# A change to a kernel

A Trainium2 kernel in raw Bass. Each change is traced through the code before it is run; then its result is given, and at the end why.

## The inputs

The reference program's inputs, by name, type and shape:

~~~text
dense_ctx: float32 [2048, 16]
ids: int32 [2048, 50]
tbl_0: float32 [125000, 16]
tbl_1: float32 [1000, 16]
tbl_2: float32 [125000, 16]
tbl_3: float32 [1000, 16]
tbl_4: float32 [125000, 16]
tbl_5: float32 [1000, 16]
tbl_6: float32 [1000, 16]
tbl_7: float32 [1000, 16]
tbl_8: float32 [1250, 16]
tbl_9: float32 [125000, 16]
tbl_10: float32 [125000, 16]
tbl_11: float32 [1250, 16]
tbl_12: float32 [12500, 16]
tbl_13: float32 [125000, 16]
tbl_14: float32 [1000, 16]
tbl_15: float32 [125000, 16]
tbl_16: float32 [1250, 16]
tbl_17: float32 [1000, 16]
tbl_18: float32 [125000, 16]
tbl_19: float32 [1250, 16]
tbl_20: float32 [1000, 16]
tbl_21: float32 [125000, 16]
tbl_22: float32 [1000, 16]
tbl_23: float32 [1250, 16]
tbl_24: float32 [125000, 16]
tbl_25: float32 [1250, 16]
tbl_26: float32 [12500, 16]
tbl_27: float32 [12500, 16]
tbl_28: float32 [12500, 16]
tbl_29: float32 [1000, 16]
tbl_30: float32 [1250, 16]
tbl_31: float32 [125000, 16]
tbl_32: float32 [125000, 16]
tbl_33: float32 [1000, 16]
tbl_34: float32 [12500, 16]
tbl_35: float32 [1250, 16]
tbl_36: float32 [1000, 16]
tbl_37: float32 [1250, 16]
tbl_38: float32 [1000, 16]
tbl_39: float32 [125000, 16]
tbl_40: float32 [1000, 16]
tbl_41: float32 [125000, 16]
tbl_42: float32 [1250, 16]
tbl_43: float32 [1250, 16]
tbl_44: float32 [1000, 16]
tbl_45: float32 [12500, 16]
tbl_46: float32 [12500, 16]
tbl_47: float32 [1250, 16]
tbl_48: float32 [1000, 16]
tbl_49: float32 [1250, 16]
W_top1: float32 [1241, 512]
b_top1: float32 [512]
W_top2: float32 [512, 256]
b_top2: float32 [256]
W_top3: float32 [256, 1]
~~~

## The kernel

This version passes the check below.

~~~python
from contextlib import ExitStack
import numpy as np
import concourse.bass as bass
from concourse import mybir
F32 = mybir.dt.float32
F16 = mybir.dt.float16
I32 = mybir.dt.int32
U32 = mybir.dt.uint32
ALU = mybir.AluOpType
ACT = mybir.ActivationFunctionType
B = 2048
DIM = 16
NF = 50
ND = 16
TILE = 128
TPC = 4
CHUNK = TILE * TPC
NCH = B // CHUNK
NTILES = B // TILE
Q = 4
SPQ = TILE // Q
HALF = SPQ // 2
TWO = 2
NP = Q // TWO
STEP = 64
COLS = TILE // TWO
EVACS = 4
SCALE = 16.0
ROWS = [125000, 1000, 125000, 1000, 125000, 1000, 1000, 1000, 1250, 125000, 125000, 1250, 12500,
        125000, 1000, 125000, 1250, 1000, 125000, 1250, 1000, 125000, 1000, 1250, 125000, 1250,
        12500, 12500, 12500, 1000, 1250, 125000, 125000, 1000, 12500, 1250, 1000, 1250, 1000,
        125000, 1000, 125000, 1250, 1250, 1000, 12500, 12500, 1250, 1000, 1250]
SMALL_SIZES = (1000, 1250)
SMALL = [f for size in SMALL_SIZES for f in range(NF) if ROWS[f] == size]
BIG = [f for f in range(NF) if ROWS[f] not in SMALL_SIZES]
FIELD = SMALL + BIG
NS, NB = len(SMALL), len(BIG)
TP = 125
KS = [ROWS[f] // TP for f in SMALL]
KOFF = [sum(KS[:j]) for j in range(NS)]
KSUM = sum(KS)
KMAX = max(KS)
GRP = 4
NG = -(-NS // GRP)
PR = 2
SLICES = [KS[q * GRP] // PR for q in range(NG)]
SOFF = [sum(SLICES[:q]) for q in range(NG + 1)]
NSL = SOFF[NG]
RING = 6
assert NSL % RING == 0 and all(KS[j] == PR * SLICES[j // GRP] for j in range(NS))
WSCALE = 64.0
ZSCALE = 16.0
JJ = NF // 2
JS = NS // 2
WORDS = 2 * DIM
ST = 11
TOP = 5
PIECES = []
_p = 0
for _g in range(4):
    _r = ST * _g + TOP + 1
    PIECES.append((_r, NF - _r, ST * _g, ST, _p, 0))
    _p += NF - _r
TOP_P = _p
for _g in range(5):
    PIECES.append((ST * _g + 1, TOP, ST * _g, TOP, TOP_P + TOP * (_g // 2), TOP * (_g % 2)))
DENSE_P = TOP_P + 3 * TOP
DENSE_R = 2
DENSE_K = ND // DENSE_R
KP = DENSE_P + DENSE_R
NCOL = NF - 1
HID1, HID2 = 512, 256
N1, N2 = HID1 // 128, HID2 // 128
PLOADS = 4
PB = [sum(KS[:min(NS, i * GRP * NG // PLOADS)]) for i in range(PLOADS + 1)]
ALL_SLICES = [(q, k) for q in range(NG) for k in range(SLICES[q])]
SPREAD = ((0, 0, 1, 2, 1, 2, 1, 2),) * (TPC - 1) + ((0, 0, 2, 2, 3, 2, 0, 0),)
PER_SLOT = NSL // TPC
EARLY = 4
assert all(sum(s) == PER_SLOT for s in SPREAD)
def slices_of(t, g):
    first = t * PER_SLOT + sum(SPREAD[t][:g])
    return ALL_SLICES[first:first + SPREAD[t][g]]
IDS_AHEAD = 3
LOAD_TURN = NG - IDS_AHEAD
IDS_BUFS = 4
IDS_COLS = NCH * NS * CHUNK // 128
MOVES = ((0, 1), (2, 3), (4, 5), (6, 7), (), (), (), ())
PIECE_INC = 16 * TWO * len(PIECES)
GATHER_INC = 16 * NB
FEED = 5
L2_STEP, L3_STEP = 6, 7
L1_MM = N1 * ST * 3
PART_ENDS = ((L1_MM // 2 - 1) * FEED // L1_MM, FEED - 1)
GRAM_CREDIT = 2 * EVACS
EVAC_CREDIT = 2
MLP_CREDIT = 8
MLPE_CREDIT = 4
HOT_CREDIT = RING
Z_CREDIT = 2
OH_CREDIT = 1
def tables_of(q):
    return range(q * GRP, min(NS, (q + 1) * GRP))
def build(nc, small, big, ids_small, ids_sample, ids_big, dense, w1, b1, w2, b2, w3, y):
    ctx = ExitStack()
    with ctx:
        def sb(name, shape, dt):
            return ctx.enter_context(nc.sbuf_tensor(name, shape, dt))
        def sem(name):
            return ctx.enter_context(nc.semaphore(name))
        ids16_dram = nc.dram_tensor("ids16_dram", (NCH * NS, CHUNK), F16).ap()
        parts = sb("parts", [128, KSUM, 2, DIM], F16)
        w1_sb = sb("w1_sb", [128, ST, 2, HID1], F16)
        w2_sb = sb("w2_sb", [128, N1, HID2], F32)
        w3_sb = sb("w3_sb", [128, N2, 128], F32)
        w3_in = sb("w3_in", [128, N2], F32)
        b1_sb = sb("b1_sb", [128, N1], F32)
        b2_sb = sb("b2_sb", [128, N2], F32)
        rows = sb("rows", [128, len(SMALL_SIZES), KMAX // PR], F32)
        odd = sb("odd", [128, TPC, NS], I32)
        ids_bc = sb("ids_bc", [128, IDS_BUFS, GRP, CHUNK], F16)
        onehot = sb("onehot", [128, RING, GRP, CHUNK], F16)
        looked = sb("looked", [128, NG, 2, TPC, 2, PR, WORDS], F16)
        gidx = sb("gidx", [128, NTILES, NB], I32)
        emb = sb("emb", [128, TPC, NB, DIM], F32)
        split = sb("split", [128, TPC, JJ, 3, DIM, 2], F16)
        TLEN = SPQ * NF
        turned = sb("turned", [128, 2, TLEN + 80], F16)
        turned2 = sb("turned2", [128, 2, TLEN + 80], F16)
        diag = sb("diag", [128, 2, HALF, Q, STEP], F16)
        gram = sb("gram", [128, 2, NCOL * COLS], F32)
        z_both = sb("z_both", [128, 2, 2 * ST * TILE], F32)
        z = z_both[:, 0, :].rearrange("p (i k b) -> p i k b", i=2, b=TILE)
        z_parts = z_both[:, 1, :].bitcast(F16).rearrange("p (i s k b) -> p i s k b", i=2, s=2, b=TILE)
        h1 = sb("h1", [128, N1, TILE], F32)
        h2 = sb("h2", [128, N2, TILE], F32)
        y_sb = sb("y_sb", [1, 2, TILE], F32)
        stage = gram[:, :, :].rearrange("p a n -> p (a n)")
        w1_f32 = z_both[:, :, :].rearrange("p a n -> p (a n)").rearrange("p (k n) -> p k n", n=HID1)
        small_f32 = stage[:, 0:KSUM * DIM].rearrange("p (k d) -> p k d", d=DIM)
        after = KSUM * DIM
        ids_i32 = stage[:, after:after + IDS_COLS].bitcast(I32)
        pair_i32 = stage[:, after + IDS_COLS:after + 2 * IDS_COLS].bitcast(I32)
        ids16 = stage[:, after + 2 * IDS_COLS:after + 2 * IDS_COLS + IDS_COLS // 2].bitcast(F16)
        gram_ps = [ctx.enter_context(nc.psum_tensor(f"gram_ps{i}", [128, 2, 512], F32)) for i in range(2)]
        look_ps = ctx.enter_context(nc.psum_tensor("look_ps", [128, 2, 512], F32))
        start_banks = (look_ps, gram_ps[0])
        mlp_ps = [ctx.enter_context(nc.psum_tensor(f"mlp_ps{i}", [128, N1, TILE], F32)) for i in range(2)]
        ids_in = sem("ids_in")
        sample_in = sem("sample_in")
        small_in = [sem(f"small_in{i}") for i in range(PLOADS)]
        pairs_made = sem("pairs_made")
        ids_cast = sem("ids_cast")
        ids_saved = sem("ids_saved")
        odd_made = sem("odd_made")
        weights_in = sem("weights_in")
        rows_made = sem("rows_made")
        cleared = sem("cleared")
        hi_made = sem("hi_made")
        parts_ready = sem("parts_ready")
        gidx_first = sem("gidx_first")
        gidx_rest = sem("gidx_rest")
        gathered = [sem(f"gathered{t}") for t in range(TPC)]
        emb_read = sem("emb_read")
        ids_bc_in = [sem(f"ids_bc_in{i}") for i in range(IDS_BUFS)]
        onehot_ready = sem("onehot_ready")
        onehot_used = sem("onehot_used")
        looked_ready = sem("looked_ready")
        picks_begun = sem("picks_begun")
        picked = sem("picked")
        moved = sem("moved")
        dve_step = sem("dve_step")
        turned_ready = sem("turned_ready")
        diag_ready = sem("diag_ready")
        gram_done = sem("gram_done")
        gram_copied = sem("gram_copied")
        w1_hi = sem("w1_hi")
        w1_lo = sem("w1_lo")
        w1_ready = sem("w1_ready")
        z_hi = sem("z_hi")
        z_split = sem("z_split")
        packed = [sem(f"packed{h}") for h in range(2)]
        packs_begun = sem("packs_begun")
        dense_in = [sem(f"dense_in{i}") for i in range(2)]
        mlp_done = sem("mlp_done")
        mlp_copied = sem("mlp_copied")
        y_out = [sem(f"y_out{i}") for i in range(2)]
        def piece_of(piece, t, a):
            r0, nr, c0, ncol, p0, k0 = piece
            return (z[p0:p0 + nr, t % 2, k0:k0 + ncol, a * COLS:(a + 1) * COLS],
                    gram[a * STEP + r0:a * STEP + r0 + nr, t % 2, c0 * COLS:(c0 + ncol) * COLS]
                    .rearrange("p (j b) -> p j b", b=COLS))
        block = ctx.enter_context(nc.Block())
        @block.sync
        def _(sp):
            def load_ids_bc(n, q):
                src = ids_of(n, q)
                if q >= IDS_BUFS:
                    sp.wait_ge(onehot_ready, n * NSL + SOFF[q - IDS_BUFS + 1])
                else:
                    sp.wait_ge(onehot_ready, n * NSL + (SOFF[NG + q - IDS_BUFS + 1] - NSL))
                put_ids_bc(src, q)
            def ids_of(n, q):
                cnt = len(tables_of(q))
                return ids16_dram[bass.ds(n * NS + q * GRP, cnt), :].unsqueeze(0).broadcast_to([128, cnt, CHUNK])
            def put_ids_bc(src, q):
                sp.dma_start(ids_bc[:, q % IDS_BUFS, 0:len(tables_of(q)), :], src)\
                  .then_inc(ids_bc_in[q % IDS_BUFS], 16)
            def load_sample_ids(n, first=False):
                src = ids_sample[bass.ds(n, 1), :, :, :].rearrange("a p t f -> (a p) t f")
                if not first:
                    sp.wait_ge(picked, n * NG)
                sp.dma_start(odd[:, :, :], src).then_inc(sample_in, 16)
            def pack(c, t, sides=range(TWO)):
                sp.wait_ge(z_split, c * TPC + (t - 1 + Z_CREDIT))
                sp.sem_inc(packs_begun, 1)
                sp.wait_ge(gram_copied, c * (EVACS * TPC) + (EVACS * t + EVACS + EVAC_CREDIT))
                for a in sides:
                    for piece in PIECES:
                        out, src = piece_of(piece, t, a)
                        sp.dma_start(out, src).then_inc(packed[t % 2], 16)
                sp.dma_start(z[DENSE_P:KP, t % 2, 0:DENSE_K, :],
                             dense[:, :, bass.ds(c * CHUNK + t * TILE, TILE)]).then_inc(dense_in[t % 2], 16)
            def half_slot(c, i, before, load, last=False):
                if i == 0 and not last:
                    load_sample_ids(c + 1)
                if load:
                    if i < LOAD_TURN:
                        load_ids_bc(c + 1, i + IDS_AHEAD)
                    else:
                        load_ids_bc(c + 2, i - LOAD_TURN)
                if i % 2 == 1 and (before or i >= 2):
                    pack(c, i // 2 - 1)
            sp.dma_start(ids_i32, ids_small).then_inc(ids_in, 16)
            sp.dma_start(small_f32[:, 0:PB[1], :], small[:, 0:PB[1], :]).then_inc(small_in[0], 16)
            sp.wait_ge(ids_cast, 1)
            sp.dma_start(ids16_dram.rearrange("r s -> (r s)").rearrange("(p n) -> p n", p=128), ids16).then_inc(ids_saved, 16)
            sp.wait_ge(ids_saved, 16)
            for q in range(IDS_BUFS):
                put_ids_bc(ids_of(0, q), q)
                if q + 1 < PLOADS:
                    sp.dma_start(small_f32[:, PB[q + 1]:PB[q + 2], :], small[:, PB[q + 1]:PB[q + 2], :])\
                      .then_inc(small_in[q + 1], 16)
            load_sample_ids(0, first=True)
            for s, d in ((w1_f32, w1), (w2_sb[:, :, :], w2), (b1_sb[:, :], b1), (b2_sb[:, :], b2),
                         (w3_in[:, :], w3)):
                sp.dma_start(s, d).then_inc(weights_in, 16)
            for i in range(2):
                sp.sem_inc(packed[i], PIECE_INC)
            for q in range(IDS_BUFS, NG):
                load_ids_bc(0, q)
            for q in range(IDS_AHEAD):
                load_ids_bc(1, q)
            for i in range(LOAD_TURN):
                if i == 2:
                    sp.wait_ge(w1_ready, 1)
                half_slot(0, i, False, True)
            with sp.Fori(0, NCH - 2) as c:
                for i in range(LOAD_TURN, 2 * TPC):
                    half_slot(c, i, True, True)
                for i in range(LOAD_TURN):
                    half_slot(c + 1, i, True, True)
            for i in range(LOAD_TURN, 2 * TPC):
                half_slot(NCH - 2, i, True, False)
            for i in range(2 * TPC):
                half_slot(NCH - 1, i, True, False, last=True)
            pack(NCH - 1, TPC - 1, (0,))
        @block.gpsimd
        def _(pool):
            def gathers(t):
                if t >= TPC:
                    pool.wait_ge(emb_read, t + 1 - TPC)
                for f in range(NB):
                    pool.indirect_dma_start(
                        emb[:, t % TPC, f, :], None, big[f],
                        bass.IndirectOffsetOnAxis(ap=gidx[:, t, f:f + 1], axis=0)).then_inc(gathered[t % TPC], 16)
            for s in range(len(SMALL_SIZES)):
                k = SMALL_SIZES[s] // TP // PR
                last = nc.gpsimd.iota(rows[0:TP, s, 0:k], [[1, k]], base=0, channel_multiplier=k,
                                      allow_small_or_imprecise_dtypes=True)
            last.then_inc(rows_made, 1)
            pool.wait_ge(gidx_first, 16)
            gathers(0)
            pool.wait_ge(gidx_rest, 16)
            for t in range(1, NTILES):
                gathers(t)
        @block.vector
        def _(dve):
            def compare(n, q, k):
                if k == 0:
                    dve.wait_ge(ids_bc_in[q % IDS_BUFS], n * (16 * NG // IDS_BUFS) + 16 * (q // IDS_BUFS + 1))
                dve.wait_ge(onehot_used, n * NSL + (SOFF[q] + k + 1 - RING + HOT_CREDIT))
                cnt = len(tables_of(q))
                size = SMALL_SIZES.index(ROWS[SMALL[q * GRP]])
                nc.vector.tensor_scalar(onehot[0:TP, (SOFF[q] + k) % RING, 0:cnt, :],
                                        ids_bc[0:TP, q % IDS_BUFS, 0:cnt, :],
                                        rows[0:TP, size, k:k + 1], None, ALU.is_equal).then_inc(onehot_ready, 1)
            def pick(n, q):
                if q == 0:
                    dve.wait_ge(odd_made, n + 1)
                dve.wait_ge(looked_ready, n * NG + (q + 1 + OH_CREDIT))
                cnt = len(tables_of(q))
                dve.sem_inc(picks_begun, 1)
                for h in range(-(-cnt // 2)):
                    na = min(2, cnt - 2 * h)
                    both = looked[:, q, h, :, 0:na, :, :].bitcast(U32)
                    first = q * GRP + 2 * h
                    mask = odd[:, :, first:first + na].unsqueeze(3)\
                        .broadcast_to([128, TPC, na, WORDS // 2])
                    last = nc.vector.copy_predicated(both[:, :, :, 0, :], mask, both[:, :, :, 1, :])
                last.then_inc(picked, 1)
            def find_odd(n):
                dve.wait_ge(sample_in, n * 16 + 16)
                nc.vector.tensor_scalar(odd[:, :, :], odd[:, :, :], 1, None, ALU.bitwise_and).then_inc(odd_made, 1)
            def compare_and_pick(n, s):
                if s == RING:
                    find_odd(n)
                q, k = ALL_SLICES[s]
                compare(n, q, k)
                if s - RING in SOFF[1:]:
                    pick(n, SOFF.index(s - RING) - 1)
            def split_products(c, t):
                dve.wait_ge(z_hi, c * TPC + (t + 1))
                nc.vector.scalar_tensor_tensor(z_parts[0:KP, t % 2, 1, :, :], z[0:KP, t % 2, :, :], ZSCALE,
                                               z_parts[0:KP, t % 2, 0, :, :], ALU.mult, ALU.subtract)\
                    .then_inc(z_split, 1)
            STEPS = 3
            def split_rows(c, t):
                dve.wait_ge(gathered[t], c * GATHER_INC + GATHER_INC)
                def of_parity(a):
                    j0 = JS + 1 - a
                    e = emb[:, t, 1 - a:NB:2, :]
                    return e, split[:, t, j0:JJ, 0, :, a], split[:, t, j0:JJ, 1, :, a]
                for a in range(2):
                    e, hi, lo = of_parity(a)
                    nc.vector.tensor_scalar(hi, e, SCALE, None, ALU.mult).then_inc(dve_step, 1)
                dve.wait_ge(dve_step, c * (STEPS * TPC) + (STEPS * t + 2))
                e, hi, lo = of_parity(0)
                nc.vector.scalar_tensor_tensor(lo, e, SCALE, hi, ALU.mult, ALU.subtract)
                e, hi, lo = of_parity(1)
                nc.vector.scalar_tensor_tensor(lo, e, SCALE, hi, ALU.mult, ALU.subtract).then_inc(emb_read, 1)
                if t == 0:
                    dve.wait_ge(moved, c + 1)
                    nc.vector.tensor_copy(
                        split[:, :, 0:JS, 2, :, :].rearrange("p t j d a -> p t j (d a)"),
                        split[:, :, 0:JS, 0, :, :].rearrange("p t j d a -> p t j (d a)"))
                nc.vector.tensor_copy(
                    split[:, t, JS:JJ, 2, :, :].rearrange("p j d a -> p j (d a)"),
                    split[:, t, JS:JJ, 0, :, :].rearrange("p j d a -> p j (d a)")).then_inc(dve_step, 1)
            def turn(c, t):
                dve.wait_ge(dve_step, c * (STEPS * TPC) + (STEPS * t + 3))
                dve.wait_ge(gram_done, c * (EVACS * TPC) + (EVACS * t + GRAM_CREDIT - EVACS))
                src = split[:, t, :, :, :, :].rearrange("p j s d a -> p j (s d a)").bitcast(U32)
                for buf, w0 in ((turned, 0), (turned2, DIM)):
                    out = buf[:, t % 2, 0:TLEN].bitcast(U32).rearrange("p (b j) -> p j b", j=JJ)
                    nc.vector.transpose(out, src[:, :, w0:w0 + WORDS]).then_inc(turned_ready, 1)
            def set_out(c, t, h):
                if h == 0:
                    dve.wait_ge(turned_ready, c * (2 * TPC) + (2 * t + 2))
                dve.wait_ge(gram_done, c * (EVACS * TPC) + (EVACS * t + EVACS // 2 * (h - 1) + GRAM_CREDIT))
                for r in range(Q):
                    p = slice(32 * r, 32 * r + 32)
                    last = nc.vector.tensor_copy(
                        diag[p, h, :, r, 0:NF].bitcast(U32),
                        turned[p, t % 2, h * HALF * NF:(h + 1) * HALF * NF].bitcast(U32)
                        .rearrange("p (b j) -> p b j", j=JJ))
                last.then_inc(diag_ready, 1)
            def slot(c, t, before, more):
                mine = range(t * PER_SLOT, (t + 1) * PER_SLOT)
                if more:
                    for s in mine[:EARLY]:
                        compare_and_pick(c + 1, s)
                if before or t >= 1:
                    set_out(c, t - 1, 1)
                if more:
                    for s in mine[EARLY:]:
                        compare_and_pick(c + 1, s)
                else:
                    split_products(c, t - 2)
                split_rows(c, t)
                turn(c, t)
                set_out(c, t, 0)
                if more and (before or t >= 2):
                    split_products(c, t - 2)
                if more and t == TPC - 1:
                    for q in range(NG):
                        if SOFF[q + 1] + RING >= NSL:
                            pick(c + 1, q)
            dve.sem_inc(z_split, Z_CREDIT)
            nc.vector.memset(w3_sb[:, :, :], 0.0)
            nc.vector.memset(turned[:, :, TLEN:], 0.0)
            nc.vector.memset(turned2[:, :, TLEN:], 0.0)
            dve.wait_ge(ids_in, 16)
            nc.vector.tensor_scalar(pair_i32, ids_i32, 1, None, ALU.logical_shift_right).then_inc(pairs_made, 1)
            dve.wait_ge(pairs_made, 1)
            nc.vector.tensor_copy(ids16, pair_i32).then_inc(ids_cast, 1)
            nc.vector.memset(diag[:, :, :, :, :], 0.0).then_inc(cleared, 1)
            dve.wait_ge(rows_made, 1)
            for s in range(NSL):
                i = SOFF.index(s) * PLOADS // NG if s in SOFF and SOFF.index(s) * PLOADS % NG == 0 else None
                if i is not None:
                    dve.wait_ge(hi_made, i + 1)
                    piece = slice(PB[i], PB[i + 1])
                    nc.vector.scalar_tensor_tensor(parts[0:TP, piece, 1, :], small_f32[0:TP, piece, :], SCALE,
                                                   parts[0:TP, piece, 0, :], ALU.mult, ALU.subtract)\
                        .then_inc(parts_ready, 1)
                compare_and_pick(0, s)
            for q in range(NG):
                if SOFF[q + 1] + RING >= NSL:
                    pick(0, q)
            for t in range(TPC):
                slot(0, t, False, True)
                if t == 0:
                    dve.wait_ge(w1_hi, NG // 2)
                    nc.vector.tensor_copy(w3_sb[:, :, 0], w3_in[:, :])
                    nc.vector.scalar_tensor_tensor(w1_sb[0:KP, :, 1, :], w1_f32[0:KP], WSCALE, w1_sb[0:KP, :, 0, :],
                                                   ALU.mult, ALU.subtract).then_inc(w1_lo, 1)
                    dve.wait_ge(w1_lo, 1)
                    nc.vector.memset(z[96:128, :, TOP:, :], 0.0).then_inc(w1_ready, 1)
            with dve.Fori(1, NCH - 1) as c:
                for t in range(TPC):
                    slot(c, t, True, True)
            for t in range(TPC):
                slot(NCH - 1, t, True, False)
            set_out(NCH - 1, TPC - 1, 1)
            split_products(NCH - 1, TPC - 2)
            split_products(NCH - 1, TPC - 1)
        @block.tensor
        def _(pe):
            def look_up(n, q, k, banks=(look_ps,)):
                if k == 0 and q + 1 >= len(banks):
                    pe.wait_ge(looked_ready, n * NG + (q + 1 - len(banks) + OH_CREDIT))
                pe.wait_ge(onehot_ready, n * NSL + (SOFF[q] + k + 1))
                js = tables_of(q)
                width = PR * WORDS
                for j in js:
                    first = j % 2 == 0
                    for t in range(TPC):
                        at = (t * 2 + j % 2) * width
                        last = nc.tensor.matmul(
                            banks[q % len(banks)][:, j % GRP // 2, at:at + width],
                            onehot[0:TP, (SOFF[q] + k) % RING, j % GRP, t * TILE:(t + 1) * TILE],
                            parts[0:TP, KOFF[j] + PR * k:KOFF[j] + PR * (k + 1), :, :].rearrange("p i s d -> p (i s d)"),
                            start=(k == 0 and first and t == 0),
                            stop=(k == SLICES[q] - 1), skip_group_check=True)
                last.then_inc(onehot_used, 1)
            def dots(c, t, g):
                if g % 4 == 0:
                    pe.wait_ge(diag_ready, c * (2 * TPC) + (2 * t + g // 4 + 1))
                if g % 2 == 0:
                    pe.wait_ge(gram_copied, c * (EVACS * TPC) + (EVACS * t + g // 2 + EVAC_CREDIT - 1))
                for i in range(4):
                    b = 4 * g + i
                    for q in range(NP):
                        at = (NP * i + q) * NF
                        o = gram_ps[g // 2 % 2][:, g % 2, at:at + NF]
                        two = diag[:, g // 4, b % HALF, TWO * q:TWO * (q + 1), :].rearrange("p r n -> p (r n)")
                        nc.tensor.matmul(o, two, turned[:, t % 2, b * NF:(b + 1) * NF], start=True, stop=False)
                        last = nc.tensor.matmul(o, two, turned2[:, t % 2, b * NF:(b + 1) * NF],
                                                start=False, stop=True)
                if g % 2 == 1:
                    last.then_inc(gram_done, 1)
            def first_layer(c, t, i):
                n, k = i // (3 * ST), i // 3 % ST
                w, x = ((0, 0), (0, 1), (1, 0))[i % 3]
                return nc.tensor.matmul(mlp_ps[n // 2][:, n % 2, :], w1_sb[0:KP, k, w, n * 128:(n + 1) * 128],
                                        z_parts[0:KP, t % 2, x, k, :], start=(k == 0 and w + x == 0),
                                        stop=(k == ST - 1 and w == 1))
            def mlp(c, t, g):
                if g < FEED:
                    if g == 0:
                        pe.wait_ge(z_split, c * TPC + (t + 1 + Z_CREDIT))
                    for i in range(g * L1_MM // FEED, (g + 1) * L1_MM // FEED):
                        part = i // (L1_MM // 2)
                        if i % (L1_MM // 2) == 0:
                            pe.wait_ge(mlp_copied, c * (4 * TPC) + (4 * t + part - 1 + MLPE_CREDIT))
                        last = first_layer(c, t, i)
                        if (i + 1) % (L1_MM // 2) == 0:
                            last.then_inc(mlp_done, 1)
                elif g == L2_STEP:
                    for part in range(2):
                        pe.wait_ge(mlp_copied, c * (4 * TPC) + (4 * t + part + 1 + MLPE_CREDIT))
                        for n in (2 * part, 2 * part + 1):
                            for o in range(N2):
                                last = nc.tensor.matmul(mlp_ps[0][:, o, :],
                                                        w2_sb[:, n, o * 128:(o + 1) * 128], h1[:, n, :],
                                                        start=(n == 0 and o == 0), stop=(n == N1 - 1),
                                                        skip_group_check=True)
                    last.then_inc(mlp_done, 1)
                elif g == L3_STEP:
                    pe.wait_ge(mlp_copied, c * (4 * TPC) + (4 * t + 3 + MLPE_CREDIT))
                    for o in range(N2):
                        last = nc.tensor.matmul(mlp_ps[1][:, 0, :], w3_sb[:, o, :], h2[:, o, :],
                                                start=(o == 0), stop=(o == N2 - 1))
                    last.then_inc(mlp_done, 1)
            def slot(c, t, before, more):
                for g in range(8):
                    if before or t >= 1:
                        dots(c, t - 1, g)
                    if before or t >= 3:
                        mlp(c, t - 3, g)
                    if more:
                        for q, k in slices_of(t, g):
                            look_up(c + 1, q, k)
            pe.sem_inc(gram_done, GRAM_CREDIT)
            pe.sem_inc(mlp_done, MLP_CREDIT)
            pe.sem_inc(onehot_used, HOT_CREDIT)
            pe.wait_ge(cleared, 1)
            for q in range(NG):
                pe.wait_ge(parts_ready, q * PLOADS // NG + 1)
                for k in range(SLICES[q]):
                    look_up(0, q, k, banks=start_banks)
            for t in range(TPC):
                if t == TPC - 1:
                    pe.wait_ge(weights_in, 16 * 5)
                    pe.wait_ge(w1_ready, 1)
                slot(0, t, False, True)
            with pe.Fori(1, NCH - 1) as c:
                for t in range(TPC):
                    slot(c, t, True, True)
            c, t = NCH - 1, TPC - 1
            slot(c, 0, True, False)
            for g in range(L3_STEP):
                mlp(c, -2, g)
            for i in range(TPC):
                for g in range(8):
                    dots(c, i, g)
                    if g == 1:
                        mlp(c, i - 2, L3_STEP)
                for g in range(L3_STEP):
                    mlp(c, i - 1, g)
            mlp(c, t - 1, L3_STEP)
            for g in (*range(FEED), L2_STEP, L3_STEP):
                mlp(c, t, g)
        @block.scalar
        def _(act):
            def copy_dots(c, t, e):
                if e == 0:
                    act.wait_ge(packed[t % 2], c * (TPC // 2 * PIECE_INC) + PIECE_INC * (t // 2 + 1))
                act.wait_ge(gram_done, c * (EVACS * TPC) + (EVACS * t + e + 1 + GRAM_CREDIT))
                rows_used = STEP + NF
                src = gram_ps[e % 2][0:rows_used, :, 0:4 * NP * NF]\
                    .rearrange("p k (b j) -> p j k b", j=NF)[:, 0:NCOL]
                n = COLS // EVACS
                out = gram[0:rows_used, t % 2, :].rearrange("p (j b) -> p j b", b=COLS)[:, :, e * n:(e + 1) * n]\
                    .rearrange("p j (k b) -> p j k b", k=2)
                nc.scalar.activation(out, src, ACT.Copy, scale=1.0 / (SCALE * SCALE)).then_inc(gram_copied, 1)
            def copy_lookups(n, q, first=False, banks=(look_ps,)):
                if q == 0 and not first:
                    act.wait_ge(moved, n)
                act.wait_ge(onehot_used, n * NSL + (SOFF[q + 1] + HOT_CREDIT))
                cnt = len(tables_of(q))
                bank = banks[q % len(banks)]
                if cnt == GRP:
                    src = bank[:, :, :]
                    out = looked[:, q, :, :, :, :, :].rearrange("p h t a i w -> p h (t a i w)")
                else:
                    src = bank[:, 0, :].rearrange("p (t w) -> p t w", t=TPC)[:, :, 0:PR * WORDS]
                    out = looked[:, q, 0, :, 0, :, :].rearrange("p t i w -> p t (i w)")
                nc.scalar.activation(out, src, ACT.Copy).then_inc(looked_ready, 1)
            def move(n, q, first=False):
                act.wait_ge(picked, n * NG + (q + 1))
                if q == 0 and not first:
                    act.wait_ge(turned_ready, n * (2 * TPC))
                cnt = len(tables_of(q))
                for h in range(-(-cnt // 2)):
                    j = (q * GRP) // 2 + h
                    na = min(2, cnt - 2 * h)
                    last = nc.scalar.activation(
                        split[:, :, j, 0:2, :, 0:na].rearrange("p t s d a -> p t (s d) a"),
                        looked[:, q, h, :, 0:na, 0, :].rearrange("p t a w -> p t w a"), ACT.Copy)
                if q == NG - 1:
                    last.then_inc(moved, 1)
            def split_products(c, t):
                act.wait_ge(packed[t % 2], c * (TPC // 2 * PIECE_INC) + PIECE_INC * (t // 2 + 2))
                act.wait_ge(dense_in[t % 2], c * (16 * TPC // 2) + 16 * (t // 2 + 1))
                act.wait_ge(mlp_done, c * (4 * TPC) + (4 * (t - 2) + 2 + MLP_CREDIT))
                nc.scalar.activation(z_parts[0:KP, t % 2, 0, :, :], z[0:KP, t % 2, :, :], ACT.Copy, scale=ZSCALE)\
                    .then_inc(z_hi, 1)
            def copy_mlp(c, t, g):
                done = c * (4 * TPC) + (4 * t + MLP_CREDIT)
                if g in PART_ENDS:
                    part = PART_ENDS.index(g)
                    act.wait_ge(mlp_done, done + (part + 1))
                    for n in (2 * part, 2 * part + 1):
                        ins = nc.scalar.activation(h1[:, n, :], mlp_ps[part][:, n % 2, :], ACT.Relu, bias=b1_sb[:, n:n + 1],
                                                   scale=1.0 / (WSCALE * ZSCALE))
                    ins.then_inc(mlp_copied, 1)
                elif g == L2_STEP:
                    act.wait_ge(mlp_done, done + 3)
                    for o in range(N2):
                        ins = nc.scalar.activation(h2[:, o, :], mlp_ps[0][:, o, :],
                                                   ACT.Relu, bias=b2_sb[:, o:o + 1])
                    ins.then_inc(mlp_copied, 1)
                elif g == L3_STEP:
                    act.wait_ge(mlp_done, done + 4)
                    act.wait_ge(y_out[t % 2], c * (16 * TPC // 2) + (16 * (t // 2) + 16))
                    nc.scalar.activation(y_sb[0:1, t % 2, :].rearrange("p (q a b) -> p a b q", q=NP, a=TWO),
                                         mlp_ps[1][0:1, 0, :].rearrange("p (a b q) -> p a b q", q=NP, a=TWO),
                                         ACT.Copy).then_inc(mlp_copied, 1)
                    act.wait_ge(mlp_copied, c * (4 * TPC) + (4 * t + 4 + MLPE_CREDIT))
                    act.dma_start(y[:, bass.ds(c * CHUNK + t * TILE, TILE)], y_sb[0:1, t % 2, :])\
                        .then_inc(y_out[t % 2], 16)
            def slot(c, t, before, more):
                for g in range(8):
                    if g % 2 == 1 and (before or t >= 1):
                        copy_dots(c, t - 1, g // 2)
                    if before or t >= 3:
                        copy_mlp(c, t - 3, g)
                    if more:
                        for q, k in slices_of(t, g):
                            if k == SLICES[q] - 1:
                                copy_lookups(c + 1, q)
                    if before and t == 0:
                        for q in MOVES[g]:
                            move(c, q)
                    if g == 4 and (before or t >= 2):
                        split_products(c, t - 2)
            act.dma_start(gidx[:, 0, :], ids_big[:, 0, :]).then_inc(gidx_first, 16)
            act.dma_start(gidx[:, 1:, :], ids_big[:, 1:, :]).then_inc(gidx_rest, 16)
            act.sem_inc(gram_copied, EVAC_CREDIT)
            act.sem_inc(mlp_copied, MLPE_CREDIT)
            act.sem_inc(looked_ready, OH_CREDIT)
            for i in range(2):
                act.sem_inc(y_out[i], 16)
            for i in range(PLOADS):
                act.wait_ge(small_in[i], 16)
                piece = slice(PB[i], PB[i + 1])
                nc.scalar.activation(parts[0:TP, piece, 0, :], small_f32[0:TP, piece, :], ACT.Copy, scale=SCALE)\
                    .then_inc(hi_made, 1)
            for q in range(NG):
                copy_lookups(0, q, first=True, banks=start_banks)
                if q >= 2:
                    move(0, q - 2, first=True)
                if q >= NG // 2:
                    if q == NG // 2:
                        act.wait_ge(weights_in, 16 * 5)
                    i = q - NG // 2
                    ks = slice(i * ST // (NG // 2), (i + 1) * ST // (NG // 2))
                    nc.scalar.activation(w1_sb[0:KP, ks, 0, :], w1_f32[0:KP, ks, :], ACT.Copy, scale=WSCALE)\
                        .then_inc(w1_hi, 1)
            for q in (NG - 2, NG - 1):
                move(0, q, first=True)
            act.wait_ge(parts_ready, PLOADS)
            act.wait_ge(ids_saved, 16)
            for t in range(TPC):
                slot(0, t, False, True)
            with act.Fori(1, NCH - 1) as c:
                for t in range(TPC):
                    slot(c, t, True, True)
            c, t = NCH - 1, TPC - 1
            slot(c, 0, True, False)
            for g in range(L3_STEP):
                copy_mlp(c, -2, g)
            for i in range(TPC):
                split_products(c, i - 1)
                for g in range(8):
                    if g % 2 == 1:
                        copy_dots(c, i, g // 2)
                    if g == 1:
                        copy_mlp(c, i - 2, L3_STEP)
                if i == t:
                    act.wait_ge(z_split, c * TPC + (t - 1 + Z_CREDIT))
                    act.wait_ge(gram_copied, c * (EVACS * TPC) + (EVACS * t + EVACS + EVAC_CREDIT))
                    for piece in PIECES:
                        out, src = piece_of(piece, t, 1)
                        act.dma_start(out, src).then_inc(packed[t % 2], 16)
                for g in range(L3_STEP):
                    copy_mlp(c, i - 1, g)
            copy_mlp(c, t - 1, L3_STEP)
            split_products(c, t)
            for g in range(8):
                copy_mlp(c, t, g)
            for i in range(2):
                act.wait_ge(y_out[i], 16 * (NTILES // 2 + 1))
def pair_rows():
    zero = NF * (NF - 1) // 2 + ND
    at = np.full((KP, ST), zero)
    seen = 0
    for r0, nr, c0, ncol, p0, k0 in PIECES:
        for r in range(nr):
            for k in range(ncol):
                if c0 + k < r0 + r:
                    i, j = sorted((FIELD[c0 + k], FIELD[r0 + r]))
                    at[p0 + r, k0 + k] = i * (2 * NF - i - 1) // 2 + j - i - 1
                    seen += 1
    assert seen == NF * (NF - 1) // 2
    for d in range(ND):
        at[DENSE_P + d // DENSE_K, d % DENSE_K] = NF * (NF - 1) // 2 + d
    return at
def kernel(**inputs):
    import concourse.bacc as bacc
    from concourse.bass_utils import run_bass_kernel_spmd
    a = {k: np.asarray(v) for k, v in inputs.items()}
    ids = a["ids"]
    small = np.concatenate([a[f"tbl_{f}"].reshape(TP, -1) for f in SMALL], axis=1).reshape(TP, KSUM, DIM)
    small = np.concatenate([small, np.zeros((128 - TP, KSUM, DIM), np.float32)])
    at = pair_rows()
    at = np.concatenate([at, np.full((128 - KP, ST), at.max())])
    w1 = np.concatenate([a["W_top1"], np.zeros((1, HID1), np.float32)])[at]
    dense = a["dense_ctx"].reshape(B // TILE, NP, TWO, SPQ, ND).transpose(4, 0, 2, 3, 1).reshape(DENSE_R, DENSE_K, B)
    by_chunk = ids[:, SMALL].reshape(NCH, CHUNK, NS).transpose(0, 2, 1).reshape(NCH * NS, CHUNK)
    arrays = {
        "small": small,
        "ids_small": by_chunk.reshape(128, IDS_COLS),
        "ids_sample": ids[:, SMALL].reshape(NCH, TPC, TILE, NS).transpose(0, 2, 1, 3),
        "ids_big": ids[:, BIG].reshape(NTILES, TILE, NB).transpose(1, 0, 2),
        "dense": dense,
        "w1": w1,
        "b1": a["b_top1"].reshape(N1, 128).T,
        "w2": a["W_top2"].reshape(N1, 128, HID2).transpose(1, 0, 2),
        "b2": a["b_top2"].reshape(N2, 128).T,
        "w3": a["W_top3"].reshape(N2, 128).T,
    }
    for f in BIG:
        arrays[f"tbl_{f}"] = a[f"tbl_{f}"]
    arrays = {k: np.ascontiguousarray(v) for k, v in arrays.items()}
    nc = bacc.Bacc("TRN2", target_bir_lowering=False, num_devices=1)
    ap = {k: nc.dram_tensor(k, v.shape, mybir.dt.from_np(v.dtype), kind="ExternalInput").ap()
          for k, v in arrays.items()}
    y = nc.dram_tensor("y", (1, B), F32, kind="ExternalOutput").ap()
    build(nc, ap["small"], [ap[f"tbl_{f}"] for f in BIG], ap["ids_small"], ap["ids_sample"], ap["ids_big"], ap["dense"],
          ap["w1"], ap["b1"], ap["w2"], ap["b2"], ap["w3"], y)
    r = run_bass_kernel_spmd(nc, [arrays], core_ids=[0])
    return r.results[0]["y"].reshape(B, 1)
~~~

## The check

Each version is built for the chip and then run in the instruction-level simulator with its race detector on. The run must end, and the outputs must be finite and agree with the reference within bounds. A version can fail by a data race, a semaphore race, a deadlock, NaN or inf, wrong values, a read of memory that it has not written, or a refusal by the build. The simulator fills memory that was never written with NaN and refuses most reads of bytes that still belong to an earlier tile.

## Change 1, to the kernel above

~~~diff
--- before.py
+++ after.py
@@ -19,12 +19,11 @@
 NTILES = B // TILE
 Q = 4
 SPQ = TILE // Q
-HALF = SPQ // 2
 TWO = 2
-NP = Q // TWO
 STEP = 64
 COLS = TILE // TWO
 EVACS = 4
+SLOTS = SPQ // TWO // EVACS
 SCALE = 16.0
 ROWS = [125000, 1000, 125000, 1000, 125000, 1000, 1000, 1000, 1250, 125000, 125000, 1250, 12500,
         125000, 1000, 125000, 1250, 1000, 125000, 1250, 1000, 125000, 1000, 1250, 125000, 1250,
@@ -125,9 +124,8 @@
         emb = sb("emb", [128, TPC, NB, DIM], F32)
         split = sb("split", [128, TPC, JJ, 3, DIM, 2], F16)
         TLEN = SPQ * NF
-        turned = sb("turned", [128, 2, TLEN + 80], F16)
-        turned2 = sb("turned2", [128, 2, TLEN + 80], F16)
-        diag = sb("diag", [128, 2, HALF, Q, STEP], F16)
+        turned = sb("turned", [128, 2, TLEN], F16)
+        turned2 = sb("turned2", [128, 2, TLEN], F16)
         gram = sb("gram", [128, 2, NCOL * COLS], F32)
         z_both = sb("z_both", [128, 2, 2 * ST * TILE], F32)
         z = z_both[:, 0, :].rearrange("p (i k b) -> p i k b", i=2, b=TILE)
@@ -142,9 +140,9 @@
         ids_i32 = stage[:, after:after + IDS_COLS].bitcast(I32)
         pair_i32 = stage[:, after + IDS_COLS:after + 2 * IDS_COLS].bitcast(I32)
         ids16 = stage[:, after + 2 * IDS_COLS:after + 2 * IDS_COLS + IDS_COLS // 2].bitcast(F16)
-        gram_ps = [ctx.enter_context(nc.psum_tensor(f"gram_ps{i}", [128, 2, 512], F32)) for i in range(2)]
+        gram_ps = ctx.enter_context(nc.psum_tensor("gram_ps", [128, Q, 512], F32))
         look_ps = ctx.enter_context(nc.psum_tensor("look_ps", [128, 2, 512], F32))
-        start_banks = (look_ps, gram_ps[0])
+        start_banks = (look_ps, gram_ps[:, 0:2, :])
         mlp_ps = [ctx.enter_context(nc.psum_tensor(f"mlp_ps{i}", [128, N1, TILE], F32)) for i in range(2)]
         ids_in = sem("ids_in")
         sample_in = sem("sample_in")
@@ -155,7 +153,6 @@
         odd_made = sem("odd_made")
         weights_in = sem("weights_in")
         rows_made = sem("rows_made")
-        cleared = sem("cleared")
         hi_made = sem("hi_made")
         parts_ready = sem("parts_ready")
         gidx_first = sem("gidx_first")
@@ -171,7 +168,6 @@
         moved = sem("moved")
         dve_step = sem("dve_step")
         turned_ready = sem("turned_ready")
-        diag_ready = sem("diag_ready")
         gram_done = sem("gram_done")
         gram_copied = sem("gram_copied")
         w1_hi = sem("w1_hi")
@@ -354,24 +350,11 @@
                 for buf, w0 in ((turned, 0), (turned2, DIM)):
                     out = buf[:, t % 2, 0:TLEN].bitcast(U32).rearrange("p (b j) -> p j b", j=JJ)
                     nc.vector.transpose(out, src[:, :, w0:w0 + WORDS]).then_inc(turned_ready, 1)
-            def set_out(c, t, h):
-                if h == 0:
-                    dve.wait_ge(turned_ready, c * (2 * TPC) + (2 * t + 2))
-                dve.wait_ge(gram_done, c * (EVACS * TPC) + (EVACS * t + EVACS // 2 * (h - 1) + GRAM_CREDIT))
-                for r in range(Q):
-                    p = slice(32 * r, 32 * r + 32)
-                    last = nc.vector.tensor_copy(
-                        diag[p, h, :, r, 0:NF].bitcast(U32),
-                        turned[p, t % 2, h * HALF * NF:(h + 1) * HALF * NF].bitcast(U32)
-                        .rearrange("p (b j) -> p b j", j=JJ))
-                last.then_inc(diag_ready, 1)
             def slot(c, t, before, more):
                 mine = range(t * PER_SLOT, (t + 1) * PER_SLOT)
                 if more:
                     for s in mine[:EARLY]:
                         compare_and_pick(c + 1, s)
-                if before or t >= 1:
-                    set_out(c, t - 1, 1)
                 if more:
                     for s in mine[EARLY:]:
                         compare_and_pick(c + 1, s)
@@ -379,7 +362,6 @@
                     split_products(c, t - 2)
                 split_rows(c, t)
                 turn(c, t)
-                set_out(c, t, 0)
                 if more and (before or t >= 2):
                     split_products(c, t - 2)
                 if more and t == TPC - 1:
@@ -388,13 +370,10 @@
                             pick(c + 1, q)
             dve.sem_inc(z_split, Z_CREDIT)
             nc.vector.memset(w3_sb[:, :, :], 0.0)
-            nc.vector.memset(turned[:, :, TLEN:], 0.0)
-            nc.vector.memset(turned2[:, :, TLEN:], 0.0)
             dve.wait_ge(ids_in, 16)
             nc.vector.tensor_scalar(pair_i32, ids_i32, 1, None, ALU.logical_shift_right).then_inc(pairs_made, 1)
             dve.wait_ge(pairs_made, 1)
             nc.vector.tensor_copy(ids16, pair_i32).then_inc(ids_cast, 1)
-            nc.vector.memset(diag[:, :, :, :, :], 0.0).then_inc(cleared, 1)
             dve.wait_ge(rows_made, 1)
             for s in range(NSL):
                 i = SOFF.index(s) * PLOADS // NG if s in SOFF and SOFF.index(s) * PLOADS % NG == 0 else None
@@ -422,7 +401,6 @@
                     slot(c, t, True, True)
             for t in range(TPC):
                 slot(NCH - 1, t, True, False)
-            set_out(NCH - 1, TPC - 1, 1)
             split_products(NCH - 1, TPC - 2)
             split_products(NCH - 1, TPC - 1)
         @block.tensor
@@ -445,19 +423,22 @@
                             stop=(k == SLICES[q] - 1), skip_group_check=True)
                 last.then_inc(onehot_used, 1)
             def dots(c, t, g):
-                if g % 4 == 0:
-                    pe.wait_ge(diag_ready, c * (2 * TPC) + (2 * t + g // 4 + 1))
+                if g == 0:
+                    pe.wait_ge(turned_ready, c * (2 * TPC) + (2 * t + 2))
+                e = g // 2
                 if g % 2 == 0:
-                    pe.wait_ge(gram_copied, c * (EVACS * TPC) + (EVACS * t + g // 2 + EVAC_CREDIT - 1))
-                for i in range(4):
-                    b = 4 * g + i
-                    for q in range(NP):
-                        at = (NP * i + q) * NF
-                        o = gram_ps[g // 2 % 2][:, g % 2, at:at + NF]
-                        two = diag[:, g // 4, b % HALF, TWO * q:TWO * (q + 1), :].rearrange("p r n -> p (r n)")
-                        nc.tensor.matmul(o, two, turned[:, t % 2, b * NF:(b + 1) * NF], start=True, stop=False)
-                        last = nc.tensor.matmul(o, two, turned2[:, t % 2, b * NF:(b + 1) * NF],
-                                                start=False, stop=True)
+                    pe.wait_ge(gram_copied, c * (EVACS * TPC) + (EVACS * t + e + EVAC_CREDIT - 1))
+                for i in range(SLOTS // 2 * (g % 2), SLOTS // 2 * (g % 2 + 1)):
+                    at = (e % 2 * SLOTS + i) * NF
+                    for a in range(TWO):
+                        b = TWO * (SLOTS * e + i) + a
+                        one = slice(b * NF, (b + 1) * NF)
+                        for buf in (turned, turned2):
+                            for r in range(Q):
+                                p = slice(32 * r, 32 * r + 32)
+                                last = nc.tensor.matmul(
+                                    gram_ps[STEP * a:STEP * a + NF, r, at:at + NF], turned[p, t % 2, one],
+                                    buf[p, t % 2, one], start=(buf is turned), stop=(buf is turned2))
                 if g % 2 == 1:
                     last.then_inc(gram_done, 1)
             def first_layer(c, t, i):
@@ -505,7 +486,6 @@
             pe.sem_inc(gram_done, GRAM_CREDIT)
             pe.sem_inc(mlp_done, MLP_CREDIT)
             pe.sem_inc(onehot_used, HOT_CREDIT)
-            pe.wait_ge(cleared, 1)
             for q in range(NG):
                 pe.wait_ge(parts_ready, q * PLOADS // NG + 1)
                 for k in range(SLICES[q]):
@@ -539,11 +519,11 @@
                     act.wait_ge(packed[t % 2], c * (TPC // 2 * PIECE_INC) + PIECE_INC * (t // 2 + 1))
                 act.wait_ge(gram_done, c * (EVACS * TPC) + (EVACS * t + e + 1 + GRAM_CREDIT))
                 rows_used = STEP + NF
-                src = gram_ps[e % 2][0:rows_used, :, 0:4 * NP * NF]\
+                src = gram_ps[0:rows_used, :, e % 2 * SLOTS * NF:(e % 2 + 1) * SLOTS * NF]\
                     .rearrange("p k (b j) -> p j k b", j=NF)[:, 0:NCOL]
                 n = COLS // EVACS
                 out = gram[0:rows_used, t % 2, :].rearrange("p (j b) -> p j b", b=COLS)[:, :, e * n:(e + 1) * n]\
-                    .rearrange("p j (k b) -> p j k b", k=2)
+                    .rearrange("p j (k b) -> p j k b", k=Q)
                 nc.scalar.activation(out, src, ACT.Copy, scale=1.0 / (SCALE * SCALE)).then_inc(gram_copied, 1)
             def copy_lookups(n, q, first=False, banks=(look_ps,)):
                 if q == 0 and not first:
@@ -595,9 +575,7 @@
                 elif g == L3_STEP:
                     act.wait_ge(mlp_done, done + 4)
                     act.wait_ge(y_out[t % 2], c * (16 * TPC // 2) + (16 * (t // 2) + 16))
-                    nc.scalar.activation(y_sb[0:1, t % 2, :].rearrange("p (q a b) -> p a b q", q=NP, a=TWO),
-                                         mlp_ps[1][0:1, 0, :].rearrange("p (a b q) -> p a b q", q=NP, a=TWO),
-                                         ACT.Copy).then_inc(mlp_copied, 1)
+                    nc.scalar.activation(y_sb[0:1, t % 2, :], mlp_ps[1][0:1, 0, :], ACT.Copy).then_inc(mlp_copied, 1)
                     act.wait_ge(mlp_copied, c * (4 * TPC) + (4 * t + 4 + MLPE_CREDIT))
                     act.dma_start(y[:, bass.ds(c * CHUNK + t * TILE, TILE)], y_sb[0:1, t % 2, :])\
                         .then_inc(y_out[t % 2], 16)
@@ -698,7 +676,8 @@
     at = pair_rows()
     at = np.concatenate([at, np.full((128 - KP, ST), at.max())])
     w1 = np.concatenate([a["W_top1"], np.zeros((1, HID1), np.float32)])[at]
-    dense = a["dense_ctx"].reshape(B // TILE, NP, TWO, SPQ, ND).transpose(4, 0, 2, 3, 1).reshape(DENSE_R, DENSE_K, B)
+    dense = a["dense_ctx"].reshape(NTILES, Q, EVACS, SLOTS, TWO, ND).transpose(5, 0, 4, 2, 1, 3)\
+        .reshape(DENSE_R, DENSE_K, B)
     by_chunk = ids[:, SMALL].reshape(NCH, CHUNK, NS).transpose(0, 2, 1).reshape(NCH * NS, CHUNK)
     arrays = {
         "small": small,
@@ -722,4 +701,5 @@
     build(nc, ap["small"], [ap[f"tbl_{f}"] for f in BIG], ap["ids_small"], ap["ids_sample"], ap["ids_big"], ap["dense"],
           ap["w1"], ap["b1"], ap["w2"], ap["b2"], ap["w3"], y)
     r = run_bass_kernel_spmd(nc, [arrays], core_ids=[0])
-    return r.results[0]["y"].reshape(B, 1)
+    by_tile = r.results[0]["y"].reshape(NTILES, TWO, EVACS, Q, SLOTS).transpose(0, 3, 2, 4, 1)
+    return by_tile.reshape(B, 1)
~~~

### Trace

1. Hunks in order.
- Constants: `HALF` and `NP` go; `SLOTS = SPQ // TWO // EVACS` = 32 // 2 // 4 = 4.
- SBUF: `turned` and `turned2` lose 80 tail columns; `diag` goes.
- PSUM: two 2-bank `gram_ps` tensors become one `[128, 4, 512]`; `start_banks` takes its banks 0 and 1.
- Semaphores `cleared` and `diag_ready` go.
- Vector: `set_out`, its calls and three memsets go.
- Tensor: `dots` now issues 32-partition matmuls into `gram_ps[64a:64a+50, r, at:at+50]` and waits on `turned_ready`; `pe.wait_ge(cleared, 1)` goes.
- Scalar: `copy_dots` reads four banks, half the used columns of each; the `y_sb` copy becomes plain.
- Host: `dense` and the result are permuted differently.

2. Space. SBUF shrinks. In PSUM, `gram_ps` takes 4 banks, `look_ps` 2 and `mlp_ps` 2 x 1 (4 x 128 fp32 = 2 KiB each), 8 in all. That is exactly the size of PSUM. The largest `at` is (1*4+3)*50 = 350, ending at column 400 < 512, so no output crosses a bank.

3. Does the sample order survive? `turned` block b of partition quadrant r holds sample 32r + b, with b = 2(4e+i)+a = 8e+2i+a. `copy_dots` puts it in column e*16 + 4r + i of gram row half a, so the z column is 64a+16e+4r+i. The `dense` transpose (5,0,4,2,1,3) of (tile, r, e, i, a, d) gives (d, tile, a, e, r, i), the same order. The result is reshaped (tile, a, e, r, i), and transpose (0,3,2,4,1) yields (tile, r, e, i, a), which is sample order. The values map correctly.

4. Contraction. Each transposed block carries 32 partitions of words: `turned` words 0..31 and `turned2` words 16..47 of hi, lo, hi. Both operands use partitions 32r..32r+31, so the row tile is r. Output starts are 0 and 64 with M = 50. The Trainium skill (TensorE) ties the row tile to the operands' start and the column tile to the output's start, at 0/32/64/96. These starts fit.

5. Do different row tiles share a bank? Row tile r always writes bank r, so the collision of two row tiles in one bank x quadrant does not arise among the dots. For the accumulation, in bank r the order is `turned` with start, then `turned2` without, for one a; no other start falls between them in that bank. The next a uses quadrants 2 and 3. Completed groups lose only bits, not data. Accumulation closes.

6. Operand buffers. `turn(c,t)` waits for `gram_done` 16c + 4t + 8 - 4, of which 8 is credit: real count 4t-4 in chunk 0, meaning all dots of slot t-2, the last user of `turned[:, t % 2]`. `dots` waits for `turned_ready` 8c+2t+2, which both transposes of slot t meet. The read and the reuse of `turned` are ordered. The tail columns had no reader, as the largest index is 32*50 = 1600 = TLEN.

7. Removed `cleared` wait. It protected `diag` and nothing that is left. The first `look_up` still waits on `parts_ready` and `onehot_ready`. Start-phase lookups in gram banks 0 and 1 (odd q) are copied before `moved`; `turn(0,0)` follows `split_rows(0,0)`, which waits on `moved` and then increments `dve_step`, which `turn` waits for. Therefore `dots(0,0,0)` cannot overwrite an uncopied lookup. No cycle appears.

8. Evacuation against the next group. Question: may ScalarE read a gram bank while TensorE writes it? The wait is `pe.wait_ge(gram_copied, ... EVACS * t + e + EVAC_CREDIT - 1)`, with credit 2.
- t=0, e=0: target 1, already met.
- t=0, e=1: target 2, already met by the credit alone.
- t=0, e=2: target 3, one real copy (e=0).
- t=2, e=1: target 10, 8 real copies, so e=0 of that tile need not be copied.
- t=3, e=3: target 16, 14 real copies, so copy e=2 (the 15th) may be running.
The wait thus holds back only the reuse of the same parity. Copy e-1 and dots e are unordered.

9. Banks of those two. Before, `gram_ps[g // 2 % 2]` and `gram_ps[e % 2]` put the parities in different banks. Now parity chooses columns: e=0 uses 0..199 and e=1 uses 200..399, both in all four banks. After g=1 of slot t=1, `dots` increments `gram_done` to 9, releasing `copy_dots(0,0,0)`. TensorE has no mlp at t=1 and `SPREAD[1]` starts 0, 0, so the next work is `dots(0,0,2)`, e=1, whose wait is met. Matmuls go to banks 0..3, partitions 0..49 and 64..113, while the activation reads `gram_ps[0:114, :, 0:200]`. The bytes are disjoint, but bank and quadrant are the same. The Trainium skill (PSUM) says a TensorE write and a ScalarE read in one bank x quadrant raise `PSUM_COLLISION` even at disjoint columns, and that ordering must be by bank x quadrant. No line orders these two. This is a PSUM bank conflict, met at the first evacuation and repeated through the run.

10. Rows between the halves. `rows_used = STEP + NF` = 114, so the copy also reads partitions 50..63. With M = 50 no dot writes them. The old `two` operand had 128 columns with `diag` padding cleared, so it wrote them. In gram banks 0 and 1 start-phase lookups wrote all 128 partitions. Banks 2 and 3 have no writer of partitions 50..63. `copy_dots(0,0,0)` therefore reads never-written PSUM for `gram[50:64]`. `PIECES` rows end at 50, so `z` and the output do not take them up. It is a second fault of the same instruction, which could be reported as G or E.

11. Rest. The `y_sb` copy is 128 to 128 on one partition. The four-dimensional copy pattern has 49 x 4 x 4 elements on both sides. `packed` and `z` accounting is unchanged.

12. Weighing. Sample order, accumulation and buffer reuse hold. Two faults meet at the first `copy_dots`: the unordered access to shared banks, whose matmuls are released before or as the activation starts, and the read of unwritten rows 50..63 in banks 2 and 3. The second is certain on every schedule. The first is unordered by any semaphore, and here the schedule makes the two overlap at once, with the matmuls already under way when the activation begins. The forecast is failure by a PSUM bank conflict, with the unwritten read as the close alternative.

Verdict before the run: it fails with a data race (chance of passing: 10 in 100).

### Result

The version read memory that it had not written, or went out of bounds.

~~~text
RuntimeError: Attempt to read data for psum tensor gram_ps (id: 1) accessed memory that's partially uninitialized
~~~

## Why change 1 failed

Another version passed the same check. Against the failing version:

~~~diff
--- before.py
+++ after.py
@@ -124,7 +124,7 @@
         emb = sb("emb", [128, TPC, NB, DIM], F32)
         split = sb("split", [128, TPC, JJ, 3, DIM, 2], F16)
         TLEN = SPQ * NF
-        turned = sb("turned", [128, 2, TLEN], F16)
+        turned = sb("turned", [128, 2, TLEN + STEP - NF], F16)
         turned2 = sb("turned2", [128, 2, TLEN], F16)
         gram = sb("gram", [128, 2, NCOL * COLS], F32)
         z_both = sb("z_both", [128, 2, 2 * ST * TILE], F32)
@@ -370,6 +370,7 @@
                             pick(c + 1, q)
             dve.sem_inc(z_split, Z_CREDIT)
             nc.vector.memset(w3_sb[:, :, :], 0.0)
+            nc.vector.memset(turned[:, :, TLEN:], 0.0)
             dve.wait_ge(ids_in, 16)
             nc.vector.tensor_scalar(pair_i32, ids_i32, 1, None, ALU.logical_shift_right).then_inc(pairs_made, 1)
             dve.wait_ge(pairs_made, 1)
@@ -423,13 +424,13 @@
                             stop=(k == SLICES[q] - 1), skip_group_check=True)
                 last.then_inc(onehot_used, 1)
             def dots(c, t, g):
-                if g == 0:
+                if g % 2 == 1:
+                    return
+                e = g // 2
+                if e == 0:
                     pe.wait_ge(turned_ready, c * (2 * TPC) + (2 * t + 2))
-                e = g // 2
-                if g % 2 == 0:
-                    pe.wait_ge(gram_copied, c * (EVACS * TPC) + (EVACS * t + e + EVAC_CREDIT - 1))
-                for i in range(SLOTS // 2 * (g % 2), SLOTS // 2 * (g % 2 + 1)):
-                    at = (e % 2 * SLOTS + i) * NF
+                pe.wait_ge(gram_copied, c * (EVACS * TPC) + (EVACS * t + e + EVAC_CREDIT))
+                for i in range(SLOTS):
                     for a in range(TWO):
                         b = TWO * (SLOTS * e + i) + a
                         one = slice(b * NF, (b + 1) * NF)
@@ -437,10 +438,10 @@
                             for r in range(Q):
                                 p = slice(32 * r, 32 * r + 32)
                                 last = nc.tensor.matmul(
-                                    gram_ps[STEP * a:STEP * a + NF, r, at:at + NF], turned[p, t % 2, one],
+                                    gram_ps[STEP * a:STEP * (a + 1), r, i * NF:(i + 1) * NF],
+                                    turned[p, t % 2, b * NF:b * NF + STEP],
                                     buf[p, t % 2, one], start=(buf is turned), stop=(buf is turned2))
-                if g % 2 == 1:
-                    last.then_inc(gram_done, 1)
+                last.then_inc(gram_done, 1)
             def first_layer(c, t, i):
                 n, k = i // (3 * ST), i // 3 % ST
                 w, x = ((0, 0), (0, 1), (1, 0))[i % 3]
@@ -519,8 +520,7 @@
                     act.wait_ge(packed[t % 2], c * (TPC // 2 * PIECE_INC) + PIECE_INC * (t // 2 + 1))
                 act.wait_ge(gram_done, c * (EVACS * TPC) + (EVACS * t + e + 1 + GRAM_CREDIT))
                 rows_used = STEP + NF
-                src = gram_ps[0:rows_used, :, e % 2 * SLOTS * NF:(e % 2 + 1) * SLOTS * NF]\
-                    .rearrange("p k (b j) -> p j k b", j=NF)[:, 0:NCOL]
+                src = gram_ps[0:rows_used, :, 0:SLOTS * NF].rearrange("p k (b j) -> p j k b", j=NF)[:, 0:NCOL]
                 n = COLS // EVACS
                 out = gram[0:rows_used, t % 2, :].rearrange("p (j b) -> p j b", b=COLS)[:, :, e * n:(e + 1) * n]\
                     .rearrange("p j (k b) -> p j k b", k=Q)
~~~

The activation in `copy_dots` reads rows that no instruction wrote. `rows_used = STEP + NF` is 114, and `src = gram_ps[0:rows_used, :, ...]` spans partitions 0 to 113 in all four banks. The dots write only `gram_ps[STEP * a:STEP * a + NF, r, at:at + NF]`, partitions 0..49 and 64..113. Rows 50..63 stay untouched. In banks 0 and 1 the starting lookups filled all 128 partitions through `start_banks`; banks 2 and 3 had no such writer. The first instruction to read them is the first copy, e=0 of the first tile: its other rows were written by the dots, hence "partially uninitialized".

The repair gives each output `STEP` = 64 rows, with stationary operand `turned[p, t % 2, b * NF:b * NF + STEP]`. For the last block, 1550 + 64 = 1614 = TLEN + 14, so the 14 tail columns are added and cleared. The gap is now really written, with unused products.

The deciding rule is the message's: PSUM must be written before it is read. On a chip the stray values would land in `gram` rows 50..63, which no entry of `PIECES` takes, so this fault alone would not change the output there; the checker refuses it all the same (not run on a chip). The old `two` operand had 128 columns and wrote every row.

The second fault, the bank conflict, is gone: the wait is now `e + EVAC_CREDIT`. In the failing version, wherever the matmuls and the activation overlap in time, it would raise `PSUM_COLLISION` by the Trainium skill's PSUM page (not run).

The trace in hindsight. Step 10 reached the real cause; step 12 misranked it. Step 12 calls the unwritten read "certain on every schedule" and the conflict unordered by any semaphore, yet forecasts the bank conflict, on the ground that the matmuls are "already under way when the activation begins". Nothing checked when the conflict would be reported against the read. The same activation needs its source at its first execution, and `rows_used` against `STEP * a + NF` with M = 50 decides that without any schedule. By step 12's own statement that the read is certain, the unwritten read had as good a claim to the forecast.

The conflict of steps 8 and 9 recounts correctly: for t=2, e=1 the target 10 less 2 credits asks 8 real copies, and for t=3, e=3 the target 16 asks 14. It holds as a fault by the skill page's bank x quadrant rule, though no run showed it, and the passing version does not have it. Step 10's hedge "could be reported as G or E" left the class open, while the check lists unwritten reads by themselves. The remaining steps recount without error.

To carry over. When a matmul's output is narrowed from all partitions to pieces, compare the partitions written in each bank with the span its evacuation reads, gaps included. A gap that is certain to be read fails the check whether or not an unordered overlap at the same instruction is reported first.
